# A change to a kernel

A Trainium2 kernel in raw Bass. Each change is traced through the code before it is run; then its result is given, and at the end why.

## The inputs

From the reference program:

~~~python
kernel_name = 'mk_conv_preact_d2_conv_nchw64_c01b0d'
~~~

The reference program's inputs, by name, type and shape:

~~~text
x: float32 [4, 64, 256, 256]
L0_conv_w_hidden: float32 [384, 64]
L0_conv_b_hidden: float32 [384]
L0_conv_w_dw: float32 [384, 3, 3]
L0_conv_b_dw: float32 [384]
L0_conv_w_proj: float32 [64, 128]
L0_conv_b_proj: float32 [64]
L0_conv_ln_w: float32 [128]
L0_conv_ln_b: float32 [128]
L1_conv_w_reduce: float32 [64, 64]
L1_conv_b_reduce: float32 [64]
L1_conv_bn_gamma: float32 [64]
L1_conv_bn_beta: float32 [64]
L1_conv_w_span: float32 [9, 64]
L1_conv_b_span: float32 [9]
L1_conv_w_conv2: float32 [64, 64, 3, 3]
L1_conv_b_conv2: float32 [64]
~~~

## The kernel

This version passes the check below. Parts that the changes do not touch are left out, as marked.

~~~python
from contextlib import ExitStack
import numpy as np
import concourse.bass as bass
from concourse import mybir
ALU = mybir.AluOpType
ACT = mybir.ActivationFunctionType
AX_X = mybir.AxisListType.X
F32 = mybir.dt.float32
F16 = mybir.dt.float16
BF16 = mybir.dt.bfloat16
EXP_AND_LN = 6
RMAX = bass.bass_isa.ReduceOp.max
P = 128
C = 64
W = 256
WP = W + 2
PATCH = 8
R = 8
KQ = 4 * C
KV = KQ + P
# ... lines 21 to 24 left out
WSCALE = 256.0
GCOL = 64
ORDER = [0, 2, 1, 3]
TAPS = [(dr, dc) for dr in (-1, 0, 1) for dc in (-1, 0, 1)]
def strips_of_layer1(strips):
    return (strips + 1 + 3) // 4 * 4
def build_program(nc, A, NI, S):
    NS = NI * S
    ROWS = NS * R
    NG = NS * 4
    NB = NS // 2
# ... lines 36 to 42 left out
    with ExitStack() as ctx:
        def sb(name, shape, dt=F32):
            return ctx.enter_context(nc.sbuf_tensor(name, shape, dt))
        def sem(name):
            return ctx.enter_context(nc.semaphore(name))
        bank_pair = [ctx.enter_context(nc.psum_tensor(f"banks{i}", [P, 2, 512], F32)) for i in range(4)]
        bank = [bank_pair[i // 2][:, i % 2, :] for i in range(8)]
        gn_scale = sb("gn_scale", [P, 2, NI])
        gn_bias = sb("gn_bias", [P, 2, NI])
        pair_avg = sb("pair_avg", [P, P])
        bn_alpha = sb("bn_alpha", [P, 1])
        bn_shift = sb("bn_shift", [P, 1])
        small = sb("small", [P, 64])
        w_hi = sb("w_hi", [P, 9, KV], F16)
# ... lines 57 to 62 stand in the diff
        own_sign = sb("own_sign", [P, 1])
        mean_w = sb("mean_w", [P, P])
        ln_wb = sb("ln_wb", [P, 2])
        proj_w = sb("proj_w", [P, C])
        proj_scale = sb("proj_scale", [P, C])
        proj_shift = sb("proj_shift", [P, C])
        b_proj = sb("b_proj", [P, 1])
        y_shift = sb("y_shift", [P, 1])
        tab0 = sb("tab0", [P, NS + 2, 6])
        x_stats = sb("x_stats", [P, NB, 24])
        with ExitStack() as ph:
            def tsb(name, shape, dt=F32):
                return ph.enter_context(nc.sbuf_tensor(name, shape, dt))
            wh = tsb("wh", [P, KV])
            w_dw = tsb("w_dw", [P, 9, KV])
            w_all = tsb("w_all", [P, 9, KV])
            bh = tsb("bh", [P, KV])
            bdw = tsb("bdw", [P, KV])
            bd = tsb("bd", [P, KV])
            btap = tsb("btap", [P, KV])
# ... lines 83 to 89 stand in the diff
            loaded = ph.enter_context(nc.semaphore("weights_loaded"))
            step = ph.enter_context(nc.semaphore("weight_step"))
            maxed = ph.enter_context(nc.semaphore("weight_max"))
            zeroed = ph.enter_context(nc.semaphore("zeros_made"))
            stored = ph.enter_context(nc.semaphore("zeros_stored"))
            turned = ph.enter_context(nc.semaphore("v_rows_turned"))
            v_loaded = ph.enter_context(nc.semaphore("v_rows_loaded"))
            transforms_loaded = ph.enter_context(nc.semaphore("transforms_loaded"))
            v_cleared = ph.enter_context(nc.semaphore("v_rows_cleared"))
            blk = ph.enter_context(nc.Block())
            loads = [(wh[:, 0:KQ], "wh"), (w_dw[:, :, 0:KQ], "w_dw"), (bh[:, 0:KQ], "b_hidden_rows"),
# ... lines 101 to 107 stand in the diff
                    sp.dma_start(v_rows.rearrange("k p -> p k"), A["v_vecs"]).then_inc(turned, 16)
                for dst, name in loads:
                    sp.dma_start(dst, A[name]).then_inc(loaded, 16)
                with nc.allow_non_contiguous_dma(reason="short rows of the transforms, once"):
                    for part in range(2):
                        for half in range(2):
                            for to, of, n in ((0, 2 * half, 2), (2, 4 + 30 * half, 30)):
                                lo, src = C * part + 32 * half + to, C * part + of
                                sp.dma_start(dft[C * half:C * half + C, part, to:to + n],
                                             A["dft"][C * half:C * half + C, src:src + n]).then_inc(transforms_loaded, 16)
                                sp.dma_start(idft[lo:lo + n], A["idft"][src:src + n]).then_inc(transforms_loaded, 16)
# ... lines 119 to 121 left out
                    for part in range(2):
                        for half in range(2):
                            lo, src = C * part + 32 * half, C * (1 - part) + 2 * half
                            sp.dma_start(idft_other[lo:lo + 2], A["idft"][src:src + 2]).then_inc(transforms_loaded, 16)
                sp.wait_ge(transforms_loaded, 16 * 28)
                sp.wait_ge(turned, 16)
                sp.dma_start(w_dw[:, :, KQ:KV], v_rows[0:9].partition_broadcast(P)).then_inc(v_loaded, 16)
                sp.wait_ge(v_cleared, 1)
                for part in range(2):
                    p0 = C + 9 * part
# ... lines 132 to 137 stand in the diff
                for r0 in range(R + ROWS, Y1R, 18):
                    k = min(18, Y1R - r0)
                    sp.dma_start(y1[:, r0:r0 + k, :], zrow[:, 0:k, :]).then_inc(stored, 16)
                    n += 16
                sp.wait_ge(stored, n)
            @blk.gpsimd
# ... lines 144 to 154 stand in the diff
                def then(ins):
                    count[0] += 1
# ... lines 157 to 163 stand in the diff
                    then(v.memset(own_sign[C + 32 * half:C + 32 * half + 2], -1.0))
                    for part in range(2):
                        lo = C * part + 32 * half
                        then(v.memset(imag_sign[lo:lo + 2], 1.0))
                then(v.scalar_tensor_tensor(idft[:], idft[:], own_sign[:, 0:1], idft_other[:], ALU.mult, ALU.add))
                then(v.tensor_tensor(sums[:], dft[:, 0, 0:2], dft[:, 1, 0:2], ALU.add))
                then(v.tensor_tensor(differences[:], dft[:, 0, 0:2], dft[:, 1, 0:2], ALU.subtract))
                then(v.tensor_scalar(dft[:, 0, 0:2], sums[:], 0.5, None, ALU.mult))
                then(v.tensor_scalar(dft[:, 1, 0:2], differences[:], 0.5, None, ALU.mult))
                then(v.tensor_scalar(proj_scale[:], proj_w[:], ln_wb[:, 0:1], None, ALU.mult))
                then(v.tensor_scalar(proj_shift[:], proj_w[:], ln_wb[:, 1:2], None, ALU.mult))
                then(v.tensor_tensor(b_proj[:], b_proj[:], y_shift[:], ALU.add))
                for t in range(9):
                    then(v.tensor_tensor(w_all[:, t, :], w_dw[:, t, :], wh[:], ALU.mult))
                then(v.tensor_tensor(btap[:], bh[:], bdw[:], ALU.mult))
# ... lines 179 to 189 stand in the diff
                then(v.tensor_copy(w_hi[:], w_all[:]))
                then(v.tensor_tensor(w_dw[:], w_all[:], w_hi[:], ALU.subtract))
                then(v.memset(w_lo_one[:], 0.0))
# ... lines 193 to 202 left out
        def group_norm_params(blk_sems, v, layer, mv, tmp, i0, i1, averages):
            step, asked, answered, count = blk_sems
            images = slice(i0, i1)
            def then(ins):
                count[0] += 1
                ins.then_inc(step, 1)
                v.wait_ge(step, count[0])
# ... lines 210 to 218 left out
            v.tensor_scalar(tmp[:, 2, :], tmp[:, 2, :], 0.0, GN_EPS, ALU.max, ALU.add).then_inc(asked, 1)
# ... lines 220 to 229 left out
        with ExitStack() as ph:
# ... lines 231 to 243 left out
            def _(sp):
                for i in range(NC):
                    if i >= 2:
                        sp.wait_ge(used, i - 1)
                    for h in range(2):
                        row = 1 + 2 * CH * i + CH * h
                        sp.dma_start(xc[C * h:C * h + C, i % 2, :].rearrange("p (r w) -> p r w", w=W),
                                     A["x"][:, row:row + CH, :]).then_inc(loaded[i % 2], 16)
# ... lines 252 to 274 left out
        with ExitStack() as ph:
            def tsb(name, shape, dt=F32):
                return ph.enter_context(nc.sbuf_tensor(name, shape, dt))
            def tsem(name):
                return ph.enter_context(nc.semaphore(name))
# ... lines 280 to 286 left out
            hi_lo = [[tsb(f"hi_lo{b}_{d}", [P, WP, R], F16) for d in range(3)] for b in range(2)]
            hi_pair = [tsb(f"hi_pair{b}", [P, WP, R], F16) for b in range(2)]
            hi_ind = [tsb(f"hi_ind{b}", [P, WP, R], F16) for b in range(2)]
# ... lines 290 to 299 left out
            v_s = [tsb(f"v_s{i}", [P, 512]) for i in range(4)]
# ... lines 301 to 319 left out
            low_made = tsem("low_made")
            stacks_ready = tsem("stacks_ready")
            qk_conv = tsem("qk_conv")
# ... lines 323 to 328 stand in the diff
            q_im_ready = tsem("q_im_ready")
            k_read = tsem("k_read")
            u_made = tsem("u_made")
# ... lines 332 to 341 left out
            fin_done = tsem("fin_done")
            fin_read = tsem("fin_read")
# ... lines 344 to 346 left out
            xs_loaded = tsem("xs_loaded")
            xs_read = tsem("xs_read")
            gn_step = tsem("gn0_next_step")
# ... lines 350 to 359 stand in the diff
                for n in range(1, NI):
                    with eng.Fori(start, n * IT - 2) as i:
                        body(i, False, True, None, False)
# ... lines 363 to 372 left out
            def _(sp):
                def load(row, b):
                    sp.dma_start(xr[b][0:C, 1:SL, :], A["x"][:, bass.ds(row, R + 2), :]).then_inc(x_loaded[b], 16)
                    sp.dma_start(xr[b][C:P, 0:SL - 1, :], A["x"][:, bass.ds(row, R + 2), :]).then_inc(x_loaded[b], 16)
                def load_res(row, b):
                    for h in range(2):
                        sp.dma_start(x_res[b][C * h:C * h + C],
                                     A["x"][:, bass.ds(row, R), 2 * GCOL * h:2 * GCOL * h + 2 * GCOL]).then_inc(res_loaded[b], 16)
# ... lines 381 to 384 left out
                def load_stats(row):
                    for h in range(2):
                        sp.dma_start(xs[C * h:C * h + C].rearrange("p (r w) -> p r w", w=W),
                                     A["x"][:, bass.ds(row + R * h, R), :]).then_inc(xs_loaded, 16)
                def body(i, first, stats, image, last):
# ... lines 390 to 397 left out
                    for b in range(2):
# ... lines 399 to 404 left out
                        if not (first and b == 0):
                            to, of_res, pairs_before = i * 2 * R + b * R, i * 2 * R + (b + 1) * R + 1, i * 4 + 2 * b
                            if not first:
                                to, of_res, pairs_before = sp.snap(to), sp.snap(of_res), sp.snap(pairs_before)
# ... lines 409 to 411 left out
                sp.dma_start(ind[:], A["ind"]).then_inc(ind_loaded, 16)
# ... lines 413 to 424 left out
            def _(pool):
# ... lines 426 to 429 left out
                def low_parts(s, half):
# ... lines 431 to 434 left out
                    nc.gpsimd.tensor_tensor(hl_all[C:P, 1 + c0:1 + c1, 1:SL], xn[C:P, c0:c1, 0:SL - 1],
                                            hi_all[C:P, 1 + c0:1 + c1, 0:SL - 1], ALU.subtract).then_inc(low_made, 1)
                    pool.wait_ge(low_made, s * 2 + (half + 1))
                def imaginary(i, k, any_before):
# ... lines 439 to 441 left out
                    nc.gpsimd.tensor_tensor(u_im[:], q_im[:], k_swap[:], ALU.mult).then_inc(u_made, 1)
                    pool.wait_ge(u_made, i * 8 + k)
                    pool.wait_ge(k_read, i * 8 + k)
                    nc.gpsimd.tensor_tensor(u[:], u[:], u_im[:], ALU.add).then_inc(u_step, 1)
# ... lines 446 to 469 left out
            def _(pe):
# ... lines 471 to 484 left out
                def conv_v(b, cg, before_last):
                    n = 0
                    def one(src, dc, w):
                        nonlocal n
                        px = src[:, GCOL * cg + dc + 1:GCOL * cg + dc + 1 + GCOL, :].rearrange("p c r -> p (c r)")
                        r = pe.matmul(b_v[:], w, px, start=n == 0, stop=n == 13)
                        n += 1
                        return r
                    for t, (dr, dc) in enumerate(TAPS):
                        one(hi_lo[b][dr + 1], dc, w_hi[:, t, KQ:KV])
                    for j, dc in enumerate((-1, 0, 1)):
                        one(hi_pair[b], dc, w_lo_pair[:, j, KQ:KV])
# ... lines 497 to 505 stand in the diff
                        last = pe.matmul(b_y[C * h:C * h + C, :], proj_scale[:], w_v[(k + h) % 4][:], start=True, stop=True)
                    last.then_inc(fin_done, 1)
                def inverse(i, k, any_before):
                    pe.wait_ge(u_ready, i * 8 + k)
                    if any_before:
                        pe.wait_ge(w_ready, i * 8 + (k - 1))
                    by_patch = b_o[:].rearrange("c (half t p x) -> c p t half x", half=2, t=2, p=2)
                    for p in range(2):
                        for t in range(2):
                            block = slice(P * (2 * p + t), P * (2 * p + t) + P)
                            last = pe.matmul(by_patch[:, p, t], u[:, block], idft[:], start=True, stop=True)
                    last.then_inc(inv_done, 1)
                def forward():
                    for part in range(2):
                        for half in range(2):
                            for p in range(2):
                                px, fr = slice(C * p, C * p + C), slice(C * part + 32 * half, C * part + 32 * half + 32)
# ... lines 523 to 528 stand in the diff
                        pe.wait_ge(fin_read, i * 4 + (k - 3) // 2)
                    for h in range(2):
                        last = pe.matmul(b_var[C * h:C * h + C, :], mean_w[:, 0:C], sq[(k + h + 1) % 2][:], start=True, stop=True)
                    last.then_inc(var_done, 1)
                def averages(image):
                    pe.wait_ge(gn_asked, 2 * image - 1)
                    for q in range(4):
                        for a in range(2):
                            made = pe.matmul(b_v[32 * q:32 * q + 32, a:a + 1], pair_avg[:, 32 * q:32 * q + 32], tmp[:, a, :],
                                             start=True, stop=True)
                    made.then_inc(gn_answered, 1)
                    pe.wait_ge(gn_asked, 2 * image)
                def body(i, first, stats, image, last):
                    for k in range(8):
                        b = k // 4
                        cg = ORDER[k % 4]
                        if k % 4 == 0:
                            pe.wait_ge(stacks_ready, i * 2 + (b + 1))
                            pe.wait_ge(hi_made, i * 2 + (b + 1))
                        for t in range(4):
                            if t % 2 == 0 and not (first and k == 0):
                                pe.wait_ge(qk_copied, i * 16 + (2 * k - 1 + t // 2))
# ... lines 551 to 574 stand in the diff
                    project(NB, 2)
                run(pe, body, tail)
            @blk.scalar
            def _(act):
                def normed(s, b, half):
# ... lines 580 to 585 left out
                    cols = slice(W // 2 * half, W // 2 * half + W // 2)
                    act.activation(xn[:, cols, 0:SL], xr[b][:, :, cols].rearrange("p s w -> p w s"), ACT.Identity,
                                   bias=par[b][:, 1:2], scale=par[b][:, 0:1]).then_inc(xn_made, 1)
                def high_parts(s):
                    act.wait_ge(xn_masked, s + 1)
                    act.copy(hi_all[:, 1:W + 1, :], xn[:]).then_inc(hi_made, 1)
                def qk_copy(i, k, h, any_before):
                    act.wait_ge(qk_conv, i * 16 + (2 * k + h + 1))
                    if any_before:
                        act.wait_ge(k_freq, i * 8 + k)
# ... lines 596 to 605 stand in the diff
                        act.wait_ge(u_step, i * 8 + (k - 1))
                    act.copy(by_block(k_swap[C:P, :]), b_k[0:C])
                    act.copy(by_block(k_swap[0:C, :]), b_k[C:P]).then_inc(k_swapped, 1)
                    act.activation(by_block(q_im[0:C, :]), b_q[C:P], ACT.Copy, scale=imag_sign[0:C, 0:1])
                    act.activation(by_block(q_im[C:P, :]), b_q[C:P], ACT.Copy, scale=imag_sign[C:P, 1:2]).then_inc(q_im_ready, 1)
                    act.copy(by_block(q_re[0:C, :]), b_q[0:C])
                    act.copy(by_block(q_re[C:P, :]), b_q[0:C]).then_inc(q_copied, 1)
                def square(i, k, ring_used):
# ... lines 614 to 616 left out
                    act.activation(sq[k % 2][:], b_o[:], ACT.Square).then_inc(sq_ready, 1)
                def root(i, k):
                    act.wait_ge(var_done, i * 4 + (k - 1) // 2)
                    act.activation(rs[:], b_var[:], ACT.Ln, bias=eps[:, 0:1]).then_inc(log_ready, 1)
                    act.wait_ge(log_ready, i * 4 + (k - 1) // 2)
                    act.activation(rs[:], rs[:], ACT.Exp, scale=-0.5).then_inc(rs_ready, 1)
                def next_root(image):
                    act.wait_ge(gn_asked, 2 * image)
                    act.activation(g_root[:, 0:1], tmp[:, 2, :], ACT.Ln).then_inc(gn_answered, 1)
                    act.wait_ge(gn_answered, 3 * image - 1)
# ... lines 627 to 649 stand in the diff
                    square(NB, 1, True)
                    root(NB, 1)
                act.add_instruction(mybir.InstLoadActFuncSet(name=nc.get_next_instruction_name(),
# ... lines 653 to 660 left out
            def _(v):
                gn_steps = [0]
                def params(s, b):
                    if not isinstance(s, int) or s >= 2:
                        v.wait_ge(xn_masked, s - 1)
                    v.tensor_copy(par[b][:], tab0[:, bass.ds(s, 1), :].rearrange("p a k -> p (a k)")).then_inc(par_ready, 1)
                def masks(s, b):
                    v.wait_ge(xn_made, s * 2 + 2)
                    v.wait_ge(par_ready, s + 1)
                    for p0, top, bottom in ((0, 1, SL - 1), (C, 0, SL - 2)):
                        for slot, col in ((top, 2), (bottom, 3)):
                            last = v.tensor_scalar(xn[p0:p0 + C, :, slot], xn[p0:p0 + C, :, slot],
                                                   par[b][p0:p0 + C, col:col + 1], None, ALU.mult)
# ... lines 674 to 680 stand in the diff
                        v.tensor_copy(hi_ind[b][C:P, 1:W + 1, 1:R - 1], ind[C:P, :, 1:R - 1])
                    v.wait_ge(hi_made, s + 1)
                    v.tensor_copy(hi_pair[b][:], hi_all[:, :, 1:1 + R])
                    v.tensor_copy(hi_ind[b][0:C], hi_all[0:C, :, 3:3 + R])
# ... lines 685 to 695 left out
                def product(i, k, any_before):
                    v.wait_ge(k_swapped, i * 8 + k)
                    v.wait_ge(q_copied, i * 8 + k)
                    if any_before:
                        v.wait_ge(inv_done, i * 8 + (k - 1))
# ... lines 701 to 710 stand in the diff
                    v.wait_ge(u_summed, i * 8 + k)
                    v.tensor_scalar(u_mean[:], u_mean[:], 1.0 / P, None, ALU.mult).then_inc(means_ready, 1)
                def finish(i, k):
# ... lines 714 to 722 left out
                    v.wait_ge(fin_done, done)
                    out = ys[sb_][:, :, GCOL * m:GCOL * m + GCOL]
                    v.tensor_tensor(t_n[:], b_y[:], rs[:], ALU.mult)
                    v.scalar_tensor_tensor(out, b_var[:].rearrange("p (c r) -> p r c", r=R), b_proj[:, 0:1],
                                           x_res[sb_][:, :, GCOL * m:GCOL * m + GCOL], ALU.add, ALU.add).then_inc(fin_read, 1)
                    v.wait_ge(fin_read, done)
                    v.tensor_tensor(out, out, t_n[:].rearrange("p (c r) -> p r c", r=R), ALU.add).then_inc(fin_step, 1)
# ... lines 730 to 732 left out
                def x_chunk(i):
                    v.wait_ge(xs_loaded, i * 32 + 32)
                    for n in range(4):
                        last = v.bn_stats(x_stats[:, bass.ds(i + (IT + LEAD), 1), 6 * n:6 * n + 6].rearrange("p a k -> p (a k)"),
                                          xs[:, 512 * n:512 * n + 512])
                    last.then_inc(xs_read, 1)
                def then(ins):
                    gn_steps[0] += 1
                    ins.then_inc(gn_step, 1)
                    v.wait_ge(gn_step, gn_steps[0])
                def next_means(image):
                    mean, var = mv[:, :, 0], mv[:, :, 1]
                    v.wait_ge(xs_read, (image + 1) * IT - (IT + LEAD))
# ... lines 746 to 749 left out
                def next_variance(image):
                    v.wait_ge(gn_answered, 3 * image - 2)
                    v.tensor_copy(tmp[:, 0:2, :], b_v[:, 0:2].rearrange("p (a i) -> p a i", i=1)).then_inc(gn_step, 1)
# ... lines 753 to 756 left out
                    v.tensor_scalar(tmp[:, 2, :], tmp[:, 2, :], 0.0, GN_EPS, ALU.max, ALU.add).then_inc(gn_asked, 1)
                def next_params(image):
                    v.wait_ge(gn_answered, 3 * image)
                    then(v.tensor_tensor(g_root[:, 2:3], g_root[:, 1:2], g_root[:, 1:2], ALU.mult))
                    then(v.tensor_tensor(g_root[:, 2:3], g_root[:, 2:3], tmp[:, 2, :], ALU.mult))
                    then(v.tensor_scalar(g_root[:, 2:3], g_root[:, 2:3], -0.5, 1.5, ALU.mult, ALU.add))
                    then(v.tensor_tensor(gn_scale[:, 0, image:image + 1], g_root[:, 2:3], g_root[:, 1:2], ALU.mult))
                    then(v.scalar_tensor_tensor(gn_bias[:, 0, image:image + 1], tmp[:, 0, :], -1.0,
                                                gn_scale[:, 0, image:image + 1], ALU.mult, ALU.mult))
                    for col, src in ((0, gn_scale), (1, gn_bias)):
                        then(v.tensor_copy(tab0[:, S * image:S * image + S, col:col + 1],
# ... lines 768 to 778 stand in the diff
                        s, b = i * 2 + (k // 4 + 1), (k // 4 + 1) % 2
# ... lines 780 to 793 stand in the diff
                            high_stacks(s, b)
                        if k % 4 == 0:
                            masks(s, b)
                def tail():
                    product(NB, 0, True)
                    times_v(NB, 0, True)
# ... lines 800 to 814 left out
        with ExitStack() as ph:
            def tsb(name, shape, dt=F32):
                return ph.enter_context(nc.sbuf_tensor(name, shape, dt))
            def tsem(name):
                return ph.enter_context(nc.semaphore(name))
# ... lines 820 to 840 left out
            def _(sp):
                for dst, name in ((wr[:], "w_reduceT"), (half_avg[:], "half_avg"), (vecs[:], "bn_vecs"),
                                  (tab1[:], "tab1")):
                    sp.dma_start(dst, A[name]).then_inc(w_loaded, 16)
# ... lines 845 to 863 left out
            def _(pe):
# ... lines 865 to 868 left out
                pe.matmul(bank[1][:, 0:NI], wr[:], gn_bias[:, 1, :], start=True, stop=True).then_inc(answered, 1)
# ... lines 870 to 889 left out
                pe.matmul(bank[1][:, 0:2], half_avg[:], acc[:, 0:2], start=True, stop=True).then_inc(answered, 1)
            @blk.vector
            def _(v):
# ... lines 893 to 897 left out
                v.tensor_scalar(mv[:, :, 0], mv[:, :, 0], y_shift[:, 0:1], None, ALU.subtract).then_inc(step, 1)
# ... lines 899 to 907 left out
                with v.Fori(0, NQ) as i:
                    for b in range(4):
                        for h in range(2):
                            v.wait_ge(r_made, i * 8 + (2 * b + h + 1))
                            v.bn_stats(rst[:, bass.ds(i * 4 + b, 1), 6 * h:6 * h + 6].rearrange("p a k -> p (a k)"),
                                       bank[2 + 2 * (b % 2) + h][:]).then_inc(r_read, 1)
# ... lines 914 to 929 left out
                v.tensor_scalar(acc[:, 7:8], acc[:, 7:8], 0.0, BN_EPS, ALU.max, ALU.add).then_inc(asked, 1)
# ... lines 931 to 945 left out
        with ExitStack() as ph:
            def tsb(name, shape, dt=F32):
                return ph.enter_context(nc.sbuf_tensor(name, shape, dt))
            def tsem(name):
                return ph.enter_context(nc.semaphore(name))
# ... lines 951 to 970 left out
            conv_b = tsb("conv_b", [P, 1])
# ... lines 972 to 1021 left out
            def _(sp):
# ... lines 1023 to 1039 left out
                def body(i, first):
                    for k in range(4):
                        to, of, of_a, of_a1 = (i * 16 + n for n in (4 * (k - 3), 4 * (k + 2), 4 * (k + 2), 4 * (k + 2) + 1))
                        normed_before, made, given = i * 4 + (k + 1), i * 4 + (k + 2), i * 4 + (k - 1)
                        given_out, stored = i * 4 + (k - 2), i * 64 + 16 * (k + 2)
                        if not first:
                            to, of, of_a, of_a1 = (sp.snap(n) for n in (to, of, of_a, of_a1))
# ... lines 1047 to 1061 left out
                for p in range(3):
                    for h in range(2):
                        sp.dma_start(sel_f[C * h + 18 * p:C * h + 18 * p + 18], A["sel"][0:18]).then_inc(w_loaded, 16)
                for dst, name in ((conv_w[:], "conv_w"), (conv_b[:], "conv_b"), (span_w[:], "span_w")):
                    sp.dma_start(dst, A[name][:, 0:32] if name == "span_w" else A[name]).then_inc(w_loaded, 16)
                for q in range(4):
                    sp.dma_start(span_b[32 * q:32 * q + 18], A["span_b"][0:18]).then_inc(w_loaded, 16)
# ... lines 1069 to 1085 left out
            def _(pool):
# ... lines 1087 to 1092 left out
                def body(i, first):
                    for k in range(4):
                        if not (first and k < 3):
# ... lines 1096 to 1099 left out
                            nc.gpsimd.tensor_tensor(res[b][:], res[b][:], ab2[b][:], ALU.add).then_inc(out_ready, 1)
# ... lines 1101 to 1110 left out
            def _(pe):
# ... lines 1112 to 1123 left out
                def conv(b, h, products):
                    for n in products:
                        j, dc = n // 3, n % 3
# ... lines 1127 to 1187 left out
            def _(act):
                def params(u, b):
                    act.copy(par[b][:], tab1[:, bass.ds(u, 1), :].rearrange("p a k -> p (a k)")).then_inc(par_ready, 1)
                def norm(u, b, src, s0, dst, col):
                    p = par[b]
                    act.activation(dst[:, 0:3, 1:W + 1], src[:, s0:s0 + 3, :], ACT.Identity,
                                   bias=p[:, 4:5], scale=p[:, 0:1])
                    return act.activation(dst[:, 3, 1:W + 1], src[:, s0 + 3, :], ACT.Identity,
                                          bias=p[:, 4 + col:5 + col], scale=p[:, col:col + 1])
# ... lines 1197 to 1216 left out
                def z_exp(i, k):
                    act.wait_ge(exp_step, i * 8 + (2 * k - 1))
                    act.activation(ab[:], ab[:], ACT.Exp, scale=-1.0).then_inc(exp_step, 1)
                def z_log(i, k):
                    act.wait_ge(exp_step, i * 8 + 2 * k)
                    act.activation(ab[:], ab[:], ACT.Ln, bias=1.0).then_inc(log_ready, 1)
                def edge_rows(i, k):
                    b, masks = (k - 1) % 2, par[(k - 1) % 4][:, 8:10]
                    act.wait_ge(z_written, i * 4 + k)
                    act.activation(z[1 - b][:, 0, 1:W + 1], z[b][:, 4, 1:W + 1], ACT.Copy, scale=masks[:, 0:1]).then_inc(row_copied, 1)
                    act.wait_ge(row_copied, i * 4 + k)
                    act.activation(z[b][:, 4, 1:W + 1], z[b][:, 4, 1:W + 1], ACT.Copy, scale=masks[:, 1:2]).then_inc(z_ready, 1)
                def bn_relu(u, h):
# ... lines 1230 to 1232 left out
                    act.activation(rn[:, 512 * h:512 * h + 512], b_r[:], ACT.Relu, bias=bn_shift[:, 0:1],
                                   scale=bn_alpha[:, 0:1]).then_inc(rn_ready, 1)
                def high_parts(u, before):
                    act.wait_ge(kern_made, u + 1)
                    if before:
                        act.wait_ge(parts_stored, u * 16)
                    act.activation(k_parts[:, 0, :], b_r[:, 0:256], ACT.Identity, bias=span_b[:, 0:1]).then_inc(high_made, 1)
# ... lines 1240 to 1299 left out
            def _(v):
# ... lines 1301 to 1320 left out
                def residual(i, k, age, h):
                    b, rb = (k - age) % 2, (k - age) % 4
                    strip = i * 4 + (k - age)
                    part = slice(512 * h, 512 * h + 512)
# ... lines 1325 to 1333 left out
                def body(i, first):
                    for k in range(4):
                        b = k % 2
                        any_1, any_2 = not (first and k < 1), not (first and k < 2)
                        for n, (dr, dc) in enumerate(TAPS):
# ... lines 1339 to 1346 left out
                            to = flat(b_x) if n == 7 else prod[n][:]
# ... lines 1348 to 1374 left out
def shape_constants(NI, S):
# ... lines 1376 to 1398 left out
    tab0 = np.ones((P, NS + 2, 6))
    tap = (m - C) % 9
# ... lines 1401 to 1413 left out
    b_sel = np.zeros((P, 2))
# ... lines 1415 to 1419 left out
    for part in range(2):
        for t, (dr, dc) in enumerate(TAPS):
# ... lines 1422 to 1435 left out
def kernel(**inputs):
# ... lines 1437 to 1440 left out
    NI, _, H, _ = x.shape
# ... lines 1442 to 1448 left out
    taps = g["L0_conv_w_dw"][:KQ].reshape(KQ, 9).T
# ... lines 1450 to 1455 left out
    for part in range(2):
        p0 = C + 9 * part
# ... lines 1458 to 1467 left out
    for part in (0, 64, 96):
# ... lines 1469 to 1477 left out
    for dc in range(3):
# ... lines 1479 to 1488 left out
    A, feeds = {}, {}
    for name, a in arrays.items():
        feeds[f"in_{name}_dram"] = a
        A[name] = nc.dram_tensor(f"in_{name}_dram", a.shape, mybir.dt.from_np(a.dtype), kind="ExternalInput").ap()
    A["out"] = nc.dram_tensor("out_0_dram", (C, R * N1, W), F32, kind="ExternalOutput").ap()
# ... lines 1494 to 1497 left out
~~~

## The check

Each version is built for the chip and then run in the instruction-level simulator with its race detector on. The run must end, and the outputs must be finite and agree with the reference within bounds. A version can fail by a data race, a semaphore race, a deadlock, NaN or inf, wrong values, a read of memory that it has not written, or a refusal by the build. The simulator fills memory that was never written with NaN and refuses most reads of bytes that still belong to an earlier tile. The race detector takes semaphore waits and drains, with what follows from them, as order. Queue order serves between TensorE's matmuls and transposes, except in the row-tile case below; on another engine it does not order a compute instruction's write after an earlier compute instruction's read, whatever the distance. It also counts as data races, when nothing orders them, two engines on one PSUM bank and 32-partition quadrant, reads included; two matmuls from different row tiles of one tiling mode into one bank and quadrant; and two Pool instructions in which different Q7 cores both read or both write the same 16 partitions, the cores being counted from each operand's start partition. A wait on an engine's compute instruction covers its earlier compute instructions. Most reads of SBUF or PSUM bytes last written under another tensor's name are refused, padding included.

## Change 1, to the kernel above

~~~diff
--- before.py
+++ after.py
@@ -57,6 +57,11 @@
         w_lo_pair = sb("w_lo_pair", [P, 3, KV], F16)
         w_lo_one = sb("w_lo_one", [P, 2, KV], F16)
         inv_wscale = sb("inv_wscale", [P, 1])
+        hid_hi = sb("hid_hi", [P, P], F16)
+        hid_lo = sb("hid_lo", [P, P], F16)
+        hid_lo_top = sb("hid_lo_top", [P, P], F16)
+        hid_bias_top = sb("hid_bias_top", [P, P], F16)
+        tap_w = sb("tap_w", [P, 11])
         dft = sb("dft", [P, 2, 32])
         idft = sb("idft", [P, P])
         imag_sign = sb("imag_sign", [P, 2])
@@ -83,7 +88,12 @@
             b_hi = tsb("b_hi", [P, KV], F16)
             b_sel = tsb("b_sel", [P, 2])
             zrow = tsb("zrow", [C, 18, W])
-            wmax = tsb("wmax", [P, 4])
+            wmax = tsb("wmax", [P, 10])
+            hid_w = tsb("hid_w", [P, P])
+            hid_b = tsb("hid_b", [P, P])
+            hid_b_hi = tsb("hid_b_hi", [P, P], F16)
+            hid_tmp = tsb("hid_tmp", [P, P])
+            row_sel = tsb("row_sel", [P, 4])
             idft_other = tsb("idft_other", [P, P])
             sums = tsb("sums", [P, 2])
             differences = tsb("differences", [P, 2])
@@ -101,7 +111,8 @@
                      (bdw[:, 0:KQ], "w_dw_rows"), (bd[:, 0:KQ], "b_dw_rows"),
                      (b_sel[:], "b_sel"), (ln_wb[:], "ln_wb"), (proj_w[:], "w_projT"),
                      (wh[0:C, KQ:KV], "v_hiddenT"), (wh[C:P, KQ:KV], "v_hiddenT"),
-                     (mean_w[:], "mean_w"), (b_proj[:], "b_proj"), (y_shift[:], "conv_b"), (tab0[:], "tab0"), (pair_avg[:], "pair_avg")]
+                     (mean_w[:], "mean_w"), (b_proj[:], "b_proj"), (y_shift[:], "conv_b"), (tab0[:], "tab0"), (pair_avg[:], "pair_avg"),
+                     (tap_w[:], "v_vecs")]
             @blk.sync
             def _(sp):
                 with nc.allow_non_contiguous_dma(reason="eleven short rows, once"):
@@ -132,6 +143,9 @@
                     sp.dma_start(bdw[p0:p0 + 9, KQ:KV], v_rows[0:9]).then_inc(v_loaded, 16)
                     sp.dma_start(bh[p0:p0 + 9, KQ:KV], v_rows[9].partition_broadcast(9)).then_inc(v_loaded, 16)
                     sp.dma_start(bd[p0 + 4:p0 + 5, KQ:KV], v_rows[10:11]).then_inc(v_loaded, 16)
+                    for n, tap in enumerate((7, 1)):
+                        sp.dma_start(row_sel[p0 + tap:p0 + tap + 1, 2 * n + part:2 * n + part + 1],
+                                     A["b_sel"][p0 + tap:p0 + tap + 1, part:part + 1]).then_inc(v_loaded, 16)
                 sp.wait_ge(zeroed, 1)
                 sp.dma_start(y1[:, 0:R, :], zrow[:, 0:R, :]).then_inc(stored, 16)
                 n = 16
@@ -144,11 +158,12 @@
             def _(pool):
                 for t in (bh, bdw, bd):
                     nc.gpsimd.memset(t[:, KQ:KV], 0.0)
+                nc.gpsimd.memset(row_sel[:], 0.0)
                 last = nc.gpsimd.memset(idft_other[:], 0.0)
                 last.then_inc(v_cleared, 1)
                 nc.gpsimd.memset(zrow[:], 0.0).then_inc(zeroed, 1)
                 pool.wait_ge(maxed, 1)
-                nc.gpsimd.partition_all_reduce(wmax[:, 2:3], wmax[:, 1:2], P, RMAX).then_inc(maxed, 1)
+                nc.gpsimd.partition_all_reduce(wmax[:, 6:8], wmax[:, 4:6], P, RMAX).then_inc(maxed, 1)
             @blk.vector
             def _(v):
                 count = [0]
@@ -157,7 +172,7 @@
                     ins.then_inc(step, 1)
                     v.wait_ge(step, count[0])
                 v.wait_ge(loaded, 16 * len(loads))
-                v.wait_ge(v_loaded, 16 * 7)
+                v.wait_ge(v_loaded, 16 * 11)
                 v.wait_ge(transforms_loaded, 16 * 28)
                 then(v.memset(own_sign[:], 1.0))
                 for half in range(2):
@@ -179,11 +194,34 @@
                 then(v.tensor_tensor(btap[:], btap[:], bd[:], ALU.add))
                 then(v.scalar_tensor_tensor(w_dw[:], w_all[:], -1.0, w_all[:], ALU.mult, ALU.max))
                 then(v.tensor_reduce(wmax[:, 0:1], w_dw[:].rearrange("p t o -> p (t o)"), AX_X, ALU.max))
+                then(v.tensor_copy(hid_w[:], wh[:, KQ:KV]))
+                then(v.tensor_copy(hid_b[:], bh[:, KQ:KV]))
+                then(v.scalar_tensor_tensor(hid_tmp[:], hid_w[:], -1.0, hid_w[:], ALU.mult, ALU.max))
+                then(v.tensor_reduce(wmax[:, 8:9], hid_tmp[:], AX_X, ALU.max))
+                then(v.scalar_tensor_tensor(hid_tmp[:], hid_b[:], -1.0, hid_b[:], ALU.mult, ALU.max))
+                then(v.tensor_reduce(wmax[:, 9:10], hid_tmp[:], AX_X, ALU.max))
+                then(v.tensor_tensor(wmax[:, 5:6], wmax[:, 8:9], wmax[:, 9:10], ALU.max))
                 then(v.scalar_tensor_tensor(bh[:], btap[:], -1.0, btap[:], ALU.mult, ALU.max))
                 then(v.tensor_reduce(wmax[:, 3:4], bh[:], AX_X, ALU.max))
-                v.tensor_tensor(wmax[:, 1:2], wmax[:, 0:1], wmax[:, 3:4], ALU.max).then_inc(maxed, 1)
+                v.tensor_tensor(wmax[:, 4:5], wmax[:, 0:1], wmax[:, 3:4], ALU.max).then_inc(maxed, 1)
                 v.wait_ge(maxed, 2)
-                then(v.tensor_scalar(wmax[:, 2:3], wmax[:, 2:3], 1e-30, None, ALU.max))
+                then(v.tensor_scalar(wmax[:, 7:8], wmax[:, 7:8], 1e-30, 1.0 / WSCALE, ALU.max, ALU.mult))
+                then(v.reciprocal(wmax[:, 8:9], wmax[:, 7:8]))
+                then(v.tensor_scalar(tap_w[:, 0:9], tap_w[:, 0:9], wmax[:, 7:8], None, ALU.mult))
+                then(v.tensor_scalar(hid_w[:], hid_w[:], wmax[:, 8:9], None, ALU.mult))
+                then(v.tensor_copy(hid_hi[:], hid_w[:]))
+                then(v.memset(hid_lo_top[:], 0.0))
+                then(v.tensor_tensor(hid_lo[0:C], hid_w[0:C], hid_hi[0:C], ALU.subtract))
+                then(v.tensor_copy(hid_lo_top[0:C], hid_lo[0:C]))
+                then(v.tensor_scalar(hid_b[:], hid_b[:], wmax[:, 8:9], None, ALU.mult))
+                then(v.tensor_copy(hid_b_hi[:], hid_b[:]))
+                then(v.tensor_tensor(hid_b[:], hid_b[:], hid_b_hi[:], ALU.subtract))
+                then(v.memset(hid_bias_top[:], 0.0))
+                for n, to in enumerate((hid_lo, hid_bias_top)):
+                    then(v.tensor_scalar(hid_tmp[:], hid_b[:], row_sel[:, 2 * n + 1:2 * n + 2], None, ALU.mult))
+                    then(v.scalar_tensor_tensor(to[C:P], hid_b_hi[C:P], row_sel[C:P, 2 * n:2 * n + 1], hid_tmp[C:P],
+                                                ALU.mult, ALU.add))
+                then(v.tensor_scalar(wmax[:, 2:3], wmax[:, 6:7], 1e-30, None, ALU.max))
                 then(v.tensor_scalar(inv_wscale[:], wmax[:, 2:3], 1.0 / WSCALE, None, ALU.mult))
                 then(v.reciprocal(wmax[:, 0:1], inv_wscale[:]))
                 then(v.tensor_scalar(w_all[:], w_all[:], wmax[:, 0:1], None, ALU.mult))
@@ -323,6 +361,9 @@
             qk_copied = tsem("qk_copied")
             v_conv = tsem("v_conv")
             v_copied = tsem("v_copied")
+            v_hidden = tsem("v_hidden")
+            v_begun = tsem("v_begun")
+            v_tapped = tsem("v_tapped")
             k_freq = tsem("k_freq")
             k_swapped = tsem("k_swapped")
             q_copied = tsem("q_copied")
@@ -350,10 +391,12 @@
             gn_asked = tsem("gn0_next_asked")
             gn_answered = tsem("gn0_next_answered")
             blk = ph.enter_context(nc.Block())
-            b_qk, b_f, b_v, b_o, b_var, b_y = (bank[0], bank[1]), (bank[2], bank[3]), bank[4], bank[5], bank[6], bank[7]
+            b_qk, b_f, b_v, b_y, b_o, b_var = (bank[0], bank[1]), (bank[2], bank[3]), bank[4], bank[5], bank[6], bank[7]
             freq = bank_pair[1][:].rearrange("p a (t c) -> p (a t) c", c=KQ)
             b_q, b_k = freq[:, :, 0:P], freq[:, :, P:KQ]
             by_block = lambda t: t.rearrange("p (g c) -> p g c", c=P)
+            hidden_v = bank_pair[2][:].rearrange("p a n -> p (a n)")[:, 182:842].rearrange("p (c r) -> p c r", r=R + 2)
+            by_column = lambda t: t.rearrange("p (c r) -> p c r", r=R)
             def run(eng, body, tail=None):
                 body(0, True, NI > 1, None, False)
                 start = 1
@@ -497,9 +540,20 @@
                     one(hi_side[b], -1, w_lo_one[:, 0, KQ:KV])
                     before_last()
                     return one(hi_ind[b], 0, w_lo_one[:, 1, KQ:KV])
+                def hidden(b, cg):
+                    for h in range(2):
+                        cols = slice(GCOL * cg + 33 * h, GCOL * cg + 33 * h + 33)
+                        out = hidden_v[:, 33 * h:33 * h + 33]
+                        pe.matmul(out[:, :, 0:R], hid_hi[:], hi_lo[b][0][:, cols, :], start=True, stop=False)
+                        pe.matmul(out[:, :, R:R + 2], hid_hi[:], hi_lo[b][2][:, cols, R - 2:R], start=False, stop=False)
+                        pe.matmul(out[:, :, 2:R + 2], hid_lo[:], hi_ind[b][:, cols, :], start=False, stop=False)
+                        pe.matmul(out[:, :, 0:2], hid_lo_top[:], hi_pair[b][:, cols, 0:2], start=False, stop=False)
+                        last = pe.matmul(out[:, :, 0:2], hid_bias_top[:], hi_ind[b][:, cols, 0:2], start=False, stop=True)
+                    last.then_inc(v_hidden, 1)
                 def project(i, k):
                     pe.wait_ge(log_ready, i * 4 + (k - 2) // 2)
                     pe.wait_ge(w_ready, i * 8 + (k - 2))
+                    pe.wait_ge(v_tapped, i * 32 + 8 * (k // 2))
                     for h in range(2):
                         pe.matmul(b_var[C * h:C * h + C, :], proj_shift[:], v_s[(k + h) % 4][:], start=True, stop=True)
                     for h in range(2):
@@ -523,6 +577,11 @@
                                 last = pe.matmul(b_f[p][fr, :], dft[px, part, :], qk[px, 2 * half:2 * half + 2, :],
                                                  start=True, stop=True)
                     last.then_inc(k_freq, 1)
+                def transform_ready(i, k, any_before):
+                    pe.wait_ge(qk_copied, i * 16 + (2 * k + 2))
+                    if any_before:
+                        pe.wait_ge(k_read, i * 8 + k)
+                        pe.wait_ge(q_copied, i * 8 + k)
                 def variance(i, k, any_before):
                     pe.wait_ge(sq_ready, i * 8 + (k - 1))
                     if any_before:
@@ -551,24 +610,31 @@
                             made = conv(b, b_qk[t // 2][:, KQ * (t % 2):KQ * (t % 2) + KQ], 4 * cg + t)
                             if t % 2:
                                 made.then_inc(qk_conv, 1)
-                            if t == 1 and k % 2 == 0 and not (first and k < 4):
+                            if t == 0 and k % 2 == 0 and not (first and k == 0):
+                                transform_ready(i, k - 1, True)
+                                forward()
+                            if t == 0 and not (first and k < 2):
+                                inverse(i, k - 1, not (first and k == 2))
+                            if t == 1 and k % 2:
+                                pe.wait_ge(v_copied, i * 4 + (k + 1) // 2)
+                                if not (first and k < 5):
+                                    pe.wait_ge(fin_read, i * 4 + (k - 3) // 2)
+                                hidden(b, cg)
+                            if t == 2 and k % 2 == 0 and not (first and k < 4):
                                 project(i, k)
                             if t == 3 and k % 2 and not (first and k < 3):
                                 variance(i, k, not (first and k < 5))
-                        if not (first and k == 0):
-                            pe.wait_ge(v_copied, i * 8 + k)
-                        if image is not None and k == 3:
-                            averages(image)
-                        def transform_ready():
-                            pe.wait_ge(qk_copied, i * 16 + (2 * k + 2))
+                        if k % 2 == 0:
                             if not (first and k == 0):
-                                pe.wait_ge(k_read, i * 8 + k)
-                                pe.wait_ge(q_copied, i * 8 + k)
-                        conv_v(b, cg, transform_ready).then_inc(v_conv, 1)
-                        forward()
-                        if not (first and k == 0):
-                            inverse(i, k, not (first and k == 1))
+                                pe.wait_ge(v_tapped, i * 32 + 8 * (k // 2))
+                            if image is not None and k == 4:
+                                averages(image)
+                            conv_v(b, cg, lambda: transform_ready(i, k, not (first and k == 0))).then_inc(v_conv, 1)
+                            forward()
                 def tail():
+                    transform_ready(NB, -1, True)
+                    forward()
+                    inverse(NB, -1, True)
                     project(NB, 0)
                     inverse(NB, 0, True)
                     variance(NB, 1, True)
@@ -596,10 +662,16 @@
                     act.activation(qk[:, 2 * h:2 * h + 2, :], b_qk[h][:].rearrange("p (t c) -> p t c", t=2),
                                    ACT.Copy, scale=inv_wscale[:, 0:1]).then_inc(qk_copied, 1)
                 def v_copy(i, k, ring_used):
-                    act.wait_ge(v_conv, i * 8 + (k + 1))
+                    act.wait_ge(v_conv, i * 4 + (k // 2 + 1))
                     if ring_used:
                         act.wait_ge(fin_done, i * 4 + (k - 4) // 2 + 1)
                     act.activation(v_s[k % 4][:], b_v[:], ACT.Copy, scale=inv_wscale[:, 0:1]).then_inc(v_copied, 1)
+                def middle_tap(i, k, ring_used):
+                    act.wait_ge(v_hidden, i * 4 + (k + 1) // 2)
+                    if ring_used:
+                        act.wait_ge(fin_done, i * 4 + (k - 4) // 2 + 1)
+                    act.activation(by_column(v_s[k % 4][:]), hidden_v[:, 1:GCOL + 1, 1:R + 1], ACT.Identity,
+                                   bias=tap_w[:, 10:11], scale=tap_w[:, 4:5]).then_inc(v_begun, 1)
                 def freq_copy(i, k, any_before):
                     act.wait_ge(k_freq, i * 8 + k)
                     if any_before:
@@ -627,23 +699,26 @@
                     act.activation(g_root[:, 1:2], g_root[:, 0:1], ACT.Exp, scale=-0.5).then_inc(gn_answered, 1)
                 def body(i, first, stats, image, last):
                     for k in range(8):
-                        if image is not None and k == 5:
+                        if image is not None and k == 6:
                             next_root(image)
                         if not (first and k == 0):
                             freq_copy(i, k, not (first and k == 1))
+                        qk_copy(i, k, 0, not (first and k == 0))
                         if not (first and k < 2):
                             square(i, k, not (first and k < 4))
-                        for h in range(2):
-                            qk_copy(i, k, h, not (first and k == 0))
+                        if k % 2:
+                            middle_tap(i, k, not (first and k < 4))
+                        if k % 4 == 1:
+                            high_parts(i * 2 + (k // 4 + 1))
+                        qk_copy(i, k, 1, not (first and k == 0))
                         if k % 2 and not (first and k < 3):
                             root(i, k)
                         if k % 4 == 3 and not (last and k == 7):
                             normed(i * 2 + (k // 4 + 2), k // 4, 0)
                         if k % 4 == 0:
                             normed(i * 2 + (k // 4 + 1), (k // 4 + 1) % 2, 1)
-                        if k % 4 == 1:
-                            high_parts(i * 2 + (k // 4 + 1))
-                        v_copy(i, k, not (first and k < 4))
+                        if k % 2 == 0:
+                            v_copy(i, k, not (first and k < 4))
                 def tail():
                     freq_copy(NB, 0, True)
                     square(NB, 0, True)
@@ -674,7 +749,7 @@
                     last.then_inc(xn_masked, 1)
                 def high_stacks(s, b):
                     if not isinstance(s, int) or s >= 2:
-                        v.wait_ge(v_conv, s * 4 - 4)
+                        v.wait_ge(qk_conv, s * 8 - 8)
                     for row, col in ((0, 4), (R - 1, 5)):
                         v.tensor_scalar(hi_ind[b][C:P, 1:W + 1, row], ind[C:P, :, row], par[b][C:P, col:col + 1], None, ALU.mult)
                     if isinstance(s, int) and s < 2:
@@ -701,10 +776,24 @@
                     v.tensor_tensor(by_block(u[:]), by_block(q_re[:]), b_k, ALU.mult).then_inc(k_read, 1)
                 def times_v(i, k, ring_used):
                     v.wait_ge(sq_ready, i * 8 + (k - 1))
-                    v.wait_ge(v_copied, i * 8 + (k - 1))
+                    if k % 2:
+                        v.wait_ge(v_tapped, i * 32 + 8 * ((k - 1) // 2))
+                    else:
+                        v.wait_ge(v_copied, i * 4 + k // 2)
                     if ring_used:
                         v.wait_ge(fin_done, i * 4 + (k - 6) // 2 + 1)
                     v.tensor_tensor(w_v[(k - 2) % 4][:], b_o[:], v_s[(k - 2) % 4][:], ALU.mult).then_inc(w_ready, 1)
+                def taps(i, k, n0, n1):
+                    v_out = by_column(v_s[k % 4][:])
+                    for n in range(n0, n1):
+                        t = n if n < 4 else n + 1
+                        dr, dc = TAPS[t]
+                        if n == 0:
+                            v.wait_ge(v_begun, i * 4 + (k + 1) // 2)
+                        else:
+                            v.wait_ge(v_tapped, i * 32 + (8 * ((k - 1) // 2) + n))
+                        v.scalar_tensor_tensor(v_out, hidden_v[:, 1 + dc:GCOL + 1 + dc, 1 + dr:R + 1 + dr], tap_w[:, t:t + 1],
+                                               v_out, ALU.mult, ALU.add).then_inc(v_tapped, 1)
                 def means(i, k):
                     v.wait_ge(u_step, i * 8 + k)
                     v.tensor_reduce(u_mean[:], u[:].rearrange("p (t c) -> p t c", t=4), AX_X, ALU.add).then_inc(u_summed, 1)
@@ -768,11 +857,9 @@
                                            src[:, 0:1, image:image + 1].to_broadcast([P, S, 1])))
                 def body(i, first, stats, image, last):
                     for k in range(8):
-                        if stats and k == 5:
-                            x_chunk(i)
                         if image is not None and k == 2:
                             next_means(image)
-                        if image is not None and k == 4:
+                        if image is not None and k == 5:
                             next_variance(image)
                         if image is not None and k == 7:
                             next_params(image)
@@ -780,14 +867,20 @@
                         if k % 4 == 3:
                             params(i * 2 + (k // 4 + 2), k // 4)
                             both_stacks(s, b)
+                        if not (first and k == 0):
+                            product(i, k, not (first and k == 1))
                         if k % 4 == 2:
                             high_below(s, b)
-                        if not (first and k == 0):
-                            product(i, k, not (first and k == 1))
                         if not (first and k < 2):
                             times_v(i, k, not (first and k < 6))
+                        if k % 2:
+                            taps(i, k, 0, 2)
                         if not (first and k == 0):
                             means(i, k)
+                        if k % 2:
+                            taps(i, k, 2, 8)
+                        if stats and k == 4:
+                            x_chunk(i)
                         if k % 2 == 0 and not (first and k < 4):
                             finish(i, k)
                         if k % 4 == 2:
~~~

### Trace

1. The diff, in its order:
- New persistent tensors `hid_hi`, `hid_lo`, `hid_lo_top`, `hid_bias_top` (F16, [P,P]) and `tap_w` [P,11].
- Setup scratch: `wmax` widens to 10 columns; `hid_w`, `hid_b`, `hid_b_hi`, `hid_tmp` and `row_sel` are added.
- One more entry in `loads`; four more `row_sel` DMAs; `v_loaded` target 7 becomes 11; `row_sel` memset on Pool; the all-reduce takes two columns.
- Vector setup makes the hidden weights and scales `tap_w`.
- New semaphores `v_hidden`, `v_begun`, `v_tapped`. Banks: `b_y`=5, `b_o`=6, `b_var`=7. `hidden_v` spans banks 4 and 5.
- PE: `hidden` added, a `v_tapped` wait in `project`, `conv_v` only at even k, forward/inverse moved, tail extended.
- ACT: `middle_tap` added, `v_copy` only at even k, reordering.
- Vector: `high_stacks` waits on `qk_conv`, `times_v` waits split, `taps` added, statistics moved.

2. Setup counts. The old `v_loaded` has 1 + 2*3 = 7 DMAs. The new loop adds 2 parts * 2 taps = 4, giving 11, as awaited. `row_sel` is memset before the `idft_other` memset carrying `v_cleared`, and SP waits for that before its writes. `tap_w` is covered by `len(loads)`. This agrees.

3. Setup values. `hid_b` is copied out of `bh` before `bh` is overwritten with the absolute value of `btap`. Columns 4 and 5 of `wmax` are both written before `maxed` reaches 1, and the reduction fills 6 and 7. Weights are multiplied by 256/max and taps by max/256, so the product is unscaled. All `hid_lo` partitions are written: 0:C by the subtraction, C:P by the loop. Each Vector step goes through `then`, which waits, except the maximum into `wmax[:, 4:5]`, which increments `maxed` and is followed by the wait for `maxed` >= 2. No ordering gap appears.

4. Does a hidden matmul cross a bank? `hidden_v` starts at float 182; 33 columns * 10 rows = 330, ending at 512. The h=0 half fills bank 4 to its end and h=1 starts bank 5. In each half the first matmul has `start=True`, rows R:R+2 then find clear bits and overwrite, and the rest add. This is the behaviour in the Trainium skill's PSUM page: the clear covers the bank and a clear bit means overwrite. Rows: `hi_lo[b][0]` covers -1..6, the last two of `hi_lo[b][2]` give 7 and 8, and `hi_ind` gives 1..8 at indices 2..9. The values line up.

5. Are the pads of `hi_ind` written? Odd k has cg 2 or 3. For cg=3, h=1, columns 225..257 are read, and 257 is a pad. The printed writes of `hi_ind[b][C:P]` cover 1:W+1 only. Any clearing of pads is in lines left out, so this point cannot be decided and carries no verdict.

6. Banks 4 and 5 in the body. At k=1 `hidden` waits `v_copied` >= 1, the read of bank 4 by ACT at k=0. At k=5 it also waits `fin_read` >= 1, the reader of `b_y` from `project` at k=4. At k=7 it waits for 2, covering k=6. In a later body, k=1 waits i*4-1, the project of k=0. `conv_v` at k=2 waits `v_tapped` >= 8, so the taps of k=1 have left bank 4. `project` at k=4 waits for 16 = two tap groups, those of k=1 and k=3, before writing bank 5. These close the PSUM overlap.

7. Stack reuse. `high_stacks` for s=2 waits `qk_conv` >= 8, the last q/k matmul group of k=3. `hidden` at k=3 is issued at t=1, ahead of that t=3 group; the matmuls complete in program order. Strip 0 is covered.

8. Statistics and delayed transforms. With `image`, PE at k=4 stops in `averages` until `gn_asked` 2*image from Vector at k=5. Vector needs `k_freq` for k=4, which is the forward of k=3 issued at PE k=4, t=0, and the project at t=2, both earlier. ACT reaches its root at k=6 after PE resumes. No cycle appears here. Likewise ACT's `middle_tap` at k=1 needs `v_hidden`; PE gives it after t=1, and ACT's first-half copy already stands ahead of it.

9. Totals of `v_tapped`. Its only increments are in `taps`, called from Vector's body when `k % 2`: k=1,3,5,7, as (0,2) and (2,8), so 8 per odd k and 32 per body. After body 0 the value is 32; after a middle body i it is 32*(i+1); after the last body, i=NB-1, it is 32*NB. The tails use i=NB, in line with counts such as `sq_ready` and `log_ready`. No hunk adds a call of `taps` to Vector's tail, and the old lines cannot contain the new function.

10. Is the wait in `project` met in the tail? The new line is `pe.wait_ge(v_tapped, i * 32 + 8 * (k // 2))`. `project(NB, 0)` asks for 32*NB, which is reached. Then comes the unchanged last line of PE's tail, `project(NB, 2)`. It asks for 32*NB + 8*(2//2) = 32*NB + 8. In the body that formula is right, since k=2 follows the k=1 taps of the same body; after the last body there is no such k=1. Nothing can supply the other 8.

11. Can anything bypass that wait? `project` has no condition around it. With PE held there, the last `fin_done` is not given, Vector's final `finish` has no projection, and the block cannot end. For any NB the gap is 8, so it does not depend on schedule.

12. Weighing. Bank sharing, stack release and the group-norm exchange close on their counts; the pad column is undecided by printed lines. The certain fault is the tail wait for 32*NB+8 against a total of 32*NB. The forecast is a hang at the end of the first-layer phase.

Verdict before the run: it deadlocks (chance of passing: 4 in 100).

### Result

The version deadlocked.

~~~text
DeadlockException: Deadlock detected!
simulate(): machine quiescent with 25 timeline(s) still parked — deadlock:
  The program has branches, so an instruction said to be still to come may never run.
  Core 0: PE is stuck at I-9132 (Matmult, kernel.py:558): v_tapped (Sem134) is 2048 and must be >= 2056. Everything found on this core that adds to it has run; DVE I-14366 (TensorScalarPtr, kernel.py:795) is the last in program order.
  Core 0: SP is stuck at I-961 (DMACopy, kernel.py:426): pair_ready (Sem154) i
~~~

## Trying a fix

Steps 9, 10 and 11 found this fault. The message puts PE at `v_tapped` 2048 against 2056: 32*NB against 32*NB + 8 with NB = 64, the wait of `project(NB, 2)`. The callers can choose the count: both tail projections follow the same final taps.

~~~diff
--- before.py
+++ after.py
@@ -554,5 +554,4 @@
                     pe.wait_ge(log_ready, i * 4 + (k - 2) // 2)
                     pe.wait_ge(w_ready, i * 8 + (k - 2))
-                    pe.wait_ge(v_tapped, i * 32 + 8 * (k // 2))
                     for h in range(2):
                         pe.matmul(b_var[C * h:C * h + C, :], proj_shift[:], v_s[(k + h) % 4][:], start=True, stop=True)
@@ -622,4 +621,5 @@
                                 hidden(b, cg)
                             if t == 2 and k % 2 == 0 and not (first and k < 4):
+                                pe.wait_ge(v_tapped, i * 32 + 8 * (k // 2))
                                 project(i, k)
                             if t == 3 and k % 2 and not (first and k < 3):
@@ -636,4 +636,5 @@
                     forward()
                     inverse(NB, -1, True)
+                    pe.wait_ge(v_tapped, NB * 32)
                     project(NB, 0)
                     inverse(NB, 0, True)
~~~

Every body projection keeps its old threshold before it writes bank 5. The tail waits once for 32*NB, which the taps reach, and no later `hidden` or `taps` touches banks 4 and 5 in that phase, so `project(NB, 2)` needs no further count. The printed tail waits on the other semaphores close. What remains is a fault hidden behind the hang: left-out tail lines, or wrong values from the new hidden weights. Passing is likely. Chance of passing: 85 in 100.

The patched version passed the check.

The run confirms that caller-chosen counts end the hang and that the check finds no further fault; the patched version was not run on a chip. This cures the fault. The body keeps its threshold, only ahead of `log_ready` and `w_ready`, and the tail waits once for `NB * 32`. No overlap and no part of the change is given up. The printed lines show no other call of `project` to mend.

## Why change 1 failed

A wait for at least a count needs that many increments from instructions that really run; the code's arithmetic decides this. The Trainium skill's page on debugging hangs lists unsatisfiable semaphore waits as a cause, so a chip would hang too (not run). Before the change `b_y` was bank 7, which no tap read; the `fin_read` wait in `variance` kept its next write behind its last reader, and `project` needed no tap count.

The trace in hindsight. The forecast was right, by the true cause. Steps 9, 10 and 11 decided it, and they hold. Step 5 rested on left-out lines and left the pad columns of `hi_ind` undecided. The failing run does not name them, and the patched version, which leaves them alone, shows that the check accepts those reads. Step 9 also faced a partly left-out Vector tail; its argument that old lines cannot call a new function is confirmed by the message. Step 8's exchange is not blamed by the message and stands in the patched version.

To carry over. When a wait is added to a helper that both a loop body and its tail call, evaluate its target with the tail's arguments and compare it with the total of all increments. A body formula may count a producer that the tail never runs.
